# A change to a kernel

A Trainium2 kernel in Tile. Each change is traced through the code before it is run; then its result is given, and at the end why.

## The inputs

The reference program's inputs, by name, type and shape:

~~~text
L0_attn_x: float32 [4, 2048, 256]
L0_attn_weight_qkv: float32 [256, 768]
L0_attn_out_w: float32 [256, 256]
L0_attn_out_b: float32 [256]
L0_ffn_W_r: float32 [256, 256]
L0_ffn_W_k: float32 [256, 256]
L0_ffn_W_v: float32 [256, 256]
L0_ffn_mu_r: float32 [256]
L0_ffn_mu_k: float32 [256]
~~~

## The kernel

This version passes the check below.

~~~python
import concourse.bass as bass
import concourse.tile as tile
from concourse import mybir
from concourse.masks import make_identity
F32 = mybir.dt.float32
F32R = mybir.dt.float32r
F16 = mybir.dt.float16
I32 = mybir.dt.int32
AF = mybir.ActivationFunctionType
ALU = mybir.AluOpType
AX = mybir.AxisListType
B, N, D = 4, 2048, 256
P = 128
CH = 512
NCH = N // CH
QB = 256
NBLK = N // QB
NG = B * NBLK
KT = N // P
EPS = 1e-5
PSC = 32768.0
XA = 8
XB = 7
def build(tc, x, wqT, wkT, wvT, owT, out_b, w_rT, w_kT, w_vT, mu_r, mu_k, out):
    nc = tc.nc
    cp = tc.alloc_tile_pool(name="cp", bufs=1)
    pool = tc.alloc_tile_pool(name="mp", bufs=1)
    ps_s = tc.alloc_tile_pool(name="ps_s", bufs=2, space=bass.MemoryType.PSUM)
    ps_z = tc.alloc_tile_pool(name="ps_z", bufs=1, space=bass.MemoryType.PSUM)
    ps_m = tc.alloc_tile_pool(name="ps_m", bufs=2, space=bass.MemoryType.PSUM)
    def new(shape, dt, tag, name, bufs):
        return pool.tile(shape, dt, tag=tag, name=name, bufs=bufs)
    def new_m(name, shape=(P, 2, QB)):
        return ps_m.tile(list(shape), F32, tag="m", name=name)
    ident = cp.tile([P, P], F32, name="ident")
    nhalf = cp.tile([P, P], F32, name="nhalf")
    bias_bc = cp.tile([P, D], F32, name="bias_bc")
    mu_rs = cp.tile([P, 2], F32, name="mu_rs")
    mu_ks = cp.tile([P, 2], F32, name="mu_ks")
    GH = cp.tile([P, 2, D], F16, name="GH")
    GL = cp.tile([P, 2, D], F16, name="GL")
    esc = cp.tile([P, 1], F32, name="esc")
    nesc = cp.tile([P, 1], F32, name="nesc")
    ones = cp.tile([1, P], F32, name="ones")
    sm = cp.tile([P, 8], F32, name="sm")
    def pair_r(name):
        return cp.tile([P, 2, D], F32R, name=name + "H"), cp.tile([P, 2, D], F32R, name=name + "L")
    Wvo, Wr, Wk, Wv = (pair_r(n) for n in ("Wvo", "Wr", "Wk", "Wv"))
    def mm_group(out_ap, pairs):
        for i, (l, r) in enumerate(pairs):
            nc.tensor.matmul(out_ap, l, r, start=(i == 0), stop=(i == len(pairs) - 1))
    def three(a, b):
        return ((a[0], b[0]), (a[0], b[1]), (a[1], b[0]))
    X, XT, TT, PTs, DEN, Z, CARRY, AS, E = {}, {}, {}, {}, {}, {}, {}, {}, {}
    def rows(t, g, n):
        b, q = divmod(g, N // n)
        return t[b, q * n:(q + 1) * n, :].rearrange("(j p) d -> p j d", p=P)
    def stats(src, name):
        n = src.shape[1]
        st = new([P, n, 6], F32, f"st{n}", "st" + name, 2)
        mv = new([P, n, 2], F32, f"mv{n}", "mv" + name, 6)
        for j in range(n):
            nc.vector.bn_stats(st[:, j, :], src[:, j, :])
        for j in range(n):
            nc.vector.bn_aggr(mv[:, j, :], st[:, j, :])
        ve = new([P, 2, n], F32, f"ve{n}", "ve" + name, 6)
        nc.vector.tensor_scalar(ve[:, 0, :], mv[:, :, 1], EPS, None, ALU.add)
        nc.vector.tensor_scalar(ve[:, 1, :], mv[:, :, 0], -1.0, None, ALU.mult)
        rs = new([P, n], F32, f"rs{n}", "rs" + name, 6)
        nc.gpsimd.tensor_tensor(rs, ve[:, 0, :], nhalf[:, 0:n], ALU.pow)
        nm = new([P, n], F32, f"nm{n}", "nm" + name, 6)
        nc.gpsimd.tensor_tensor(nm, ve[:, 1, :], rs, ALU.mult)
        return nm, rs
    def eng(e):
        return {"dve": nc.vector, "pool": nc.gpsimd}[e]
    def norm(e, dst, src, nm, rs, j):
        if e == "act":
            nc.scalar.activation(dst, src, AF.Identity, bias=nm[:, j:j + 1], scale=rs[:, j:j + 1])
        else:
            eng(e).tensor_scalar(dst, src, rs[:, j:j + 1], nm[:, j:j + 1], ALU.mult, ALU.add)
    def half(T, g, tag):
        if g % 2 == 0:
            T[g // 2] = new([P, 4, 3, P], F16, tag, f"{tag}{g // 2}", 8)
        return T[g // 2][:, 2 * (g % 2):2 * (g % 2) + 2]
    def a_load(g):
        AS[g] = {"x": new([P, 2, D], F32, "xa", f"xa{g}", XA)}
        nc.sync.dma_start(out=AS[g]["x"], in_=rows(x, g, QB))
    def a_stats(g):
        AS[g]["st"] = stats(AS[g]["x"], f"a{g}")
    def a_norm(g, e1="pool", e2="pool"):
        S = AS[g]
        nm, rs = S["st"]
        S["X"] = half(X, g, "X")
        for j in range(2):
            norm(e1, S["X"][:, j, 0:2, :].rearrange("p a d -> p (a d)"), S["x"][:, j, :], nm, rs, j)
        for j in range(2):
            xh = S["x"][:, j, P:D]
            norm(e2, xh, xh, nm, rs, j)
    def a_split(g, e="dve"):
        Xh = AS[g]["X"]
        eng(e).tensor_tensor(Xh[:, :, 2, :], AS[g]["x"][:, :, P:D], Xh[:, :, 1, :], ALU.subtract)
    def a_tr(g):
        nc.sync.dma_start_transpose(out=half(XT, g, "XT").rearrange("p j a t -> p (j a) t"),
                                    in_=AS.pop(g)["X"].rearrange("p j a d -> p (j a d)"))
    def t_mm(g):
        js = slice(2 * (g % 2), 2 * (g % 2) + 2)
        xl, xhH, xhL = (XT[g // 2][:, js, a, :] for a in range(3))
        ps = new_m(f"tps{g}")
        for m in range(2):
            ms = slice(m * P, (m + 1) * P)
            mm_group(ps[:, m, :], [(GH[:, 0, ms], xl), (GL[:, 0, ms], xl), (GH[:, 1, ms], xhH),
                                   (GL[:, 1, ms], xhH), (GH[:, 1, ms], xhL)])
        TT[g] = ps
    def t_hi(g):
        tH = new([P, 2, QB], F16, "tH", f"tH{g}", 2)
        nc.scalar.copy(tH, TT[g])
        TT[g] = (TT[g], tH)
    def t_lo(g):
        ps, tH = TT[g]
        tL = new([P, 2, QB], F16, "tL", f"tL{g}", 2)
        nc.vector.tensor_tensor(tL, ps, tH, ALU.subtract)
        TT[g] = (tH, tL)
    def s_mm(g, i, h, s):
        tH, tL = TT[g]
        qs = slice(i * P, (i + 1) * P)
        for k in range(2):
            xl, xhH, xhL = (XT[(g // NBLK) * NCH + 2 * h + k][:, :, a, :] for a in range(3))
            mm_group(s[:, k, :], [(tH[:, 0, qs], xl), (tL[:, 0, qs], xl), (tH[:, 1, qs], xhH),
                                  (tL[:, 1, qs], xhH), (tH[:, 1, qs], xhL)])
    def pv(g, kts, cs=(0, 1)):
        if g not in Z:
            Z[g] = ps_z.tile([P, 2, 512], F32, tag="z", name=f"z{g}")
        z, PT = Z[g], PTs[g]
        for kt in kts:
            xl, xhH, xhL = (X[(g // NBLK) * NCH + kt // 4][:, kt % 4, a, :] for a in range(3))
            pH, pL = PT[:, kt // 8, kt % 8, :], PT[:, kt // 8, 8 + kt % 8, :]
            for c in cs:
                prs = ((xhH, pH), (xhH, pL), (xhL, pH)) if c else ((xl, pH), (xl, pL))
                for n, (a, p) in enumerate(prs):
                    nc.tensor.matmul(z[:, c, 0:QB], a, p, start=(kt == 0 and n == 0),
                                     stop=(kt == KT - 1 and n == len(prs) - 1))
    def hl_pair(name):
        return new([P, 2, QB], F32R, "H", "H" + name, 5), new([P, 2, QB], F32R, "L", "L" + name, 5)
    def tok_mm(ps, A, W):
        for j in range(2):
            ts = slice(j * P, (j + 1) * P)
            mm_group(ps[:, j, :], [(a[:, c, ts], w[:, c, :]) for c in range(2) for a, w in three(A, W)])
    class Block:
        def __init__(self, g):
            self.g = g
            self.q = g % NBLK
        def t(self, tag, bufs=2, dt=F32):
            return new([P, 2, QB], dt, tag, f"{tag}{self.g}_", bufs)
        def load(self):
            self.x = self.t("x", XB)
            nc.sync.dma_start(out=self.x, in_=rows(x, self.g, QB))
        def zout(self, cs=slice(0, 2)):
            if cs.start == 0:
                self.z = hl_pair(f"z{self.g}")
            (H, L), z = self.z, Z[self.g][:, cs, 0:QB]
            nc.scalar.copy(H[:, cs, :], z)
            nc.vector.tensor_tensor(L[:, cs, :], z, H[:, cs, :].bitcast(F32), ALU.subtract)
        def proj(self):
            self.ps = new_m(f"op{self.g}")
            tok_mm(self.ps, self.z, Wvo)
        def y_ln2(self):
            g = self.g
            dn = DEN[g]
            ds = new([P, 2], F32, "ds", f"ds{g}", 2)
            nc.vector.tensor_tensor(ds, dn[:, :, 0], dn[:, :, 1], ALU.add)
            nc.vector.tensor_scalar(ds, ds, PSC, None, ALU.mult)
            rd = new([P, 2], F32, "rd", f"rd{g}", 2)
            nc.vector.reciprocal(rd, ds)
            self.y = self.t("y")
            for j in range(2):
                nc.vector.scalar_tensor_tensor(self.y[:, j, :], self.ps[:, j, :], rd[:, j:j + 1], bias_bc,
                                               ALU.mult, ALU.add)
            self.st = stats(self.y, f"b{g}")
        def x1(self, ns=("act", "act"), e="pool"):
            nm, rs = self.st
            for j in range(2):
                norm(ns[j], self.y[:, j, :], self.y[:, j, :], nm, rs, j)
            eng(e).tensor_tensor(self.x, self.x, self.y, ALU.add)
        def ln3(self):
            self.st = stats(self.x, f"c{self.g}")
        def h_norm(self, ns=("act", "act")):
            nm, rs = self.st
            self.h = self.t("h")
            for j in range(2):
                norm(ns[j], self.h[:, j, :], self.x[:, j, :], nm, rs, j)
        def h_tr(self):
            self.ps = new_m(f"ht{self.g}")
            for c in range(2):
                for j in range(2):
                    nc.tensor.transpose(self.ps[:, c, j * P:(j + 1) * P], self.h[:, j, c * P:(c + 1) * P], ident)
        def h_out(self, e="pool"):
            g = self.g
            self.hT = hT = new([P, 2, QB + 1], F32, "hT", f"hT{g}", 2)
            if self.q == 0:
                nc.gpsimd.memset(hT[:, :, 0:1], 0.0)
            else:
                nc.gpsimd.tensor_copy(hT[:, :, 0:1], E[g - 1].hT[:, :, QB:QB + 1])
            nc.scalar.copy(hT[:, :, 1:QB + 1], self.ps)
            self.dd = self.t("dd", 1)
            eng(e).tensor_tensor(self.dd, hT[:, :, 1:QB + 1], hT[:, :, 0:QB], ALU.subtract)
        def mix(self, nm, mu):
            m = self.t("m" + nm, 1)
            for c in range(2):
                nc.vector.scalar_tensor_tensor(m[:, c, :], self.dd[:, c, :], mu[:, c:c + 1],
                                               self.hT[:, c, 0:QB], ALU.mult, ALU.add)
            return m
        def k_mix(self):
            self.k = self.split("k", self.mix("k", mu_ks), "dve")
        def r_mix(self):
            self.r = self.split("r", self.mix("r", mu_rs), "pool")
        def mixes(self):
            self.mk, self.mr = self.mix("k", mu_ks), self.mix("r", mu_rs)
        def split(self, nm, m, e="pool"):
            H, L = hl_pair(f"{nm}{self.g}")
            nc.scalar.copy(H, m)
            eng(e).tensor_tensor(L, m, H.bitcast(F32), ALU.subtract)
            return H, L
        def splits(self):
            self.k, self.r = self.split("k", self.mk), self.split("r", self.mr)
        def k_mm(self):
            self.ps = new_m(f"k{self.g}")
            for m in range(2):
                ms = slice(m * P, (m + 1) * P)
                mm_group(self.ps[:, m, :], [(w[:, c, ms], a[:, c, :]) for c in range(2) for w, a in three(Wk, self.k)])
        def k_act(self):
            self.ka = ka = self.t("ka", 1)
            self.kas = hl_pair(f"ka{self.g}")
            nc.scalar.activation(ka, self.ps, AF.Relu)
            nc.vector.scalar_tensor_tensor(ka, self.ps, 0.0, ka, ALU.max, ALU.mult)
            nc.scalar.copy(self.kas[0], ka)
        def k_lo(self):
            H, L = self.kas
            nc.vector.tensor_tensor(L, self.ka, H.bitcast(F32), ALU.subtract)
        def r_mm(self):
            self.ps = new_m(f"r{self.g}")
            tok_mm(self.ps, self.r, Wr)
        def r_act(self):
            self.th = self.t("th", 1)
            nc.scalar.activation(self.th, self.ps, AF.Tanh, scale=0.5)
        def o_mm(self):
            self.ps = new_m(f"o{self.g}")
            tok_mm(self.ps, self.kas, Wv)
        def y4(self):
            self.y = self.t("y4")
            nc.vector.scalar_tensor_tensor(self.y, self.th, 1.0, self.ps, ALU.add, ALU.mult)
        def ln4(self):
            self.st = stats(self.y, f"d{self.g}")
        def fin(self, **kw):
            self.x1(**kw)
        def store(self):
            nc.sync.dma_start(out=rows(out, self.g, QB), in_=self.x)
    srcs = {"wq": wqT, "wk": wkT, "wv": wvT, "ow": owT, "w_k": w_kT, "w_r": w_rT, "w_v": w_vT}
    tags = {"wq": ("mk", 1), "wk": ("mr", 1), "wv": ("h", 2), "ow": ("y", 2), "w_k": ("ka", 1), "w_r": ("th", 1),
            "w_v": ("y4", 2), "w16": ("x", XB), "wvo": ("dd", 1)}
    W = {}
    def scratch(k):
        tag, bufs = tags[k]
        W[k] = new([P, 2, D], F32, tag, "scr_" + k, bufs)
    def w_load(eng_q, *ks):
        for k in ks:
            scratch(k)
            eng_q.dma_start(out=W[k], in_=srcs[k].rearrange("(c p) d -> p c d", p=P))
    def low(k, n, copy):
        w16 = W["w16"].rearrange("p c d -> p (c d)").bitcast(F16).rearrange("p (a c d) -> p a c d", a=4, c=2)[:, n]
        copy(w16, W[k][:, :, 0:P])
        copy(W[k][:, :, 0:P], w16)
    def outer(ps, a, b):
        for c in range(2):
            mm_group(ps[:, c, :], [(a[:, e, c * P:(c + 1) * P], b[:, e, :]) for e in range(2)])
    def split_w(src, pair):
        nc.scalar.copy(pair[0], src)
        nc.vector.tensor_tensor(pair[1], src, pair[0].bitcast(F32), ALU.subtract)
    def g_scale(gps):
        gm, gb, p2, rp = (sm[:, i:i + 1] for i in range(4))
        gmx = sm[0:1, 4:5]
        nc.vector.tensor_reduce(gm, gps, AX.XY, ALU.max, apply_absolute_value=True)
        mt = new_m("mt", (1, P))
        nc.tensor.transpose(mt, gm, ident)
        yield
        nc.vector.tensor_reduce(gmx, mt, AX.X, ALU.max)
        gbp = new_m("gbp", (P, 1))
        nc.tensor.matmul(gbp, ones, gmx, start=True, stop=True)
        yield
        nc.vector.tensor_scalar(gb, gbp, 2.0 ** -100, None, ALU.max)
        nc.vector.tensor_scalar(p2.bitcast(I32), gb.bitcast(I32), 0x7F800000, None, ALU.bitwise_and)
        nc.vector.reciprocal(rp, p2)
        nc.vector.tensor_scalar(rp, rp, 64.0, None, ALU.mult)
        nc.scalar.activation(GH, gps, AF.Copy, scale=rp)
        yield
        nc.vector.scalar_tensor_tensor(GL, gps, rp, GH, ALU.mult, ALU.subtract)
        nc.vector.tensor_scalar(esc, p2, 1.0 / 1024.0, None, ALU.mult)
        nc.vector.tensor_scalar(nesc, p2, -1.0 / 1024.0, None, ALU.mult)
        yield
    def head():
        nc.gpsimd.memset(nhalf, -0.5)
        nc.scalar.activation(ones, nhalf[0:1, :], AF.Copy, scale=-2.0)
        make_identity(nc, ident)
        scratch("w16")
        w_load(nc.sync, "wq")
        w_load(nc.scalar, "wk")
        for g in range(NBLK):
            a_load(g)
        low("wq", 0, nc.scalar.copy)
        low("wk", 1, nc.scalar.copy)
        gps = new_m("gps")
        outer(gps, W["wq"], W["wk"])
        gs = g_scale(gps)
        def n1(g):
            a_norm(g, "act", "pool" if g in POOLED else "dve")
        def n2(g):
            a_split(g, "pool" if g in POOLED else "dve")
            a_tr(g)
        POOLED = (2, 4, 6)
        a_stats(0)
        a_stats(1)
        n1(0)
        a_stats(2)
        n2(0)
        n1(1)
        next(gs)
        n2(1)
        a_stats(3)
        n1(2)
        n2(2)
        next(gs)
        a_stats(4)
        n1(3)
        next(gs)
        n2(3)
        a_stats(5)
        n1(4)
        next(gs)
        t_mm(0)
        n2(4)
        a_stats(6)
        n1(5)
        t_hi(0)
        n2(5)
        a_stats(7)
        t_lo(0)
        n1(6)
        n2(6)
        n1(7)
        n2(7)
        w_load(nc.sync, "wv", "ow", "w_k", "w_r", "w_v")
        nc.sync.dma_start(out=bias_bc, in_=out_b.partition_broadcast(P))
        nc.sync.dma_start(out=mu_ks, in_=mu_k.rearrange("(c p) -> p c", p=P))
        nc.sync.dma_start(out=mu_rs, in_=mu_r.rearrange("(c p) -> p c", p=P))
        low("wv", 2, nc.scalar.copy)
        a_load(NBLK)
    def rest_1():
        scratch("wvo")
        nc.scalar.copy(W["wvo"], W["vps"])
        split_w(W["wvo"], Wvo)
    def rest_2():
        split_w(W["w_k"], Wk)
        split_w(W["w_r"], Wr)
    def rest_3():
        nc.vector.tensor_scalar(W["w_v"], W["w_v"], 0.5, None, ALU.mult)
        split_w(W["w_v"], Wv)
    def hooks(it, i):
        e0, e1, e2, e3 = (E.get(it - d) for d in (2, 3, 4, 5))
        w1, pa, ms, w3, pb, end = [], [], [], [], [], []
        def on(e, lst, *names):
            if e is not None:
                lst += [getattr(e, n) for n in names]
        if i == 0:
            on(e0, w1, "zout")
            on(e3, w1, "y4")
            on(e1, w1, "h_norm")
            on(e0, pa, "proj")
            on(e1, pa, "h_tr")
            on(e1, ms, "h_out")
            on(e0, w3, "y_ln2")
            on(e3, w3, "ln4")
            on(e2, pb, "k_mm")
        else:
            on(e2, w1, "k_act")
            on(e0, w1, "x1")
            on(e3, w1, "fin")
            on(e2, pa, "r_mm")
            on(e2, ms, "r_act")
            on(e2, w3, "k_lo")
            on(e1, w3, "mixes")
            on(e0, w3, "ln3")
            on(e2, pb, "o_mm")
            on(e1, end, "splits")
            on(e3, end, "store")
            on(E.get(it), end, "load")
            if 1 <= it < NG - 1:
                pa.insert(0, lambda: t_mm(it + 1))
                ms.insert(0, lambda: t_hi(it + 1))
                w3.insert(0, lambda: t_lo(it + 1))
        if it == 1:
            pb.append(rest_2 if i else rest_1)
        elif it == 2 and i == 0:
            pb.append(rest_3)
        b, q = divmod(it, NBLK)
        s = 2 * q + i
        for j in range(NBLK):
            g = (b + 1) * NBLK + j
            s0 = 2 * j if j < NBLK - 1 else 2 * j - 1
            for gg, s1 in ((g, s0 + (g == NBLK)), (g + NBLK, s0 + 2 * NBLK)):
                if NBLK <= gg < NG:
                    k = s - s1
                    if k == -1:
                        end.append(lambda g=gg: a_load(g))
                    elif k == 0:
                        w3.append(lambda g=gg: a_stats(g))
                    elif k == 1:
                        w1.append(lambda g=gg: a_norm(g))
                        w3.append(lambda g=gg: a_split(g))
                        end.append(lambda g=gg: a_tr(g))
        return w1, pa, ms, w3, pb, end
    def run(fs):
        for f in fs:
            f()
    class Scores:
        def __init__(self, g, i):
            self.g, self.i, self.n = g, i, f"{g}_{i}"
            if i == 0:
                E[g] = Block(g)
                PTs[g] = new([P, 2, KT, QB], F16, "PT", f"PT{g}", 2)
                DEN[g] = new([P, 2, 2], F32, "den", f"den{g}", 3)
            self.mx = new([P, 2], F32, "mx", f"mx{self.n}", 3)
            self.s, self.p, self.hl = [None] * 2, [None] * 2, [None] * 2
        def mm(self, h, pl=ps_s, tag="s"):
            self.s[h] = pl.tile([P, 2, 512], F32, tag=tag, name=f"s{self.n}_{h}")
            s_mm(self.g, self.i, h, self.s[h])
        def max(self, h):
            nc.vector.tensor_reduce(self.mx[:, h:h + 1], self.s[h], AX.XY, ALU.max)
        def bias(self):
            self.bb = new([P, 1], F32, "bb", f"bb{self.n}", 3)
            nc.vector.tensor_scalar(self.bb, self.mx[:, 0:1], self.mx[:, 1:2], nesc, ALU.max, ALU.mult)
        def exp(self, h):
            self.p[h] = new([P, 1024], F32, "p", f"p{self.n}_{h}", 3)
            nc.scalar.activation(self.p[h], self.s[h].rearrange("p a q -> p (a q)"), AF.Exp, bias=self.bb, scale=esc,
                                 accum_out=DEN[self.g][:, self.i, h:h + 1])
        def hi(self, h):
            self.hl[h] = new([P, 2, 1024], F16, "hl", f"hl{self.n}_{h}", 3)
            nc.scalar.activation(self.hl[h][:, 0, :], self.p[h], AF.Copy, scale=PSC)
        def lo(self, h):
            hl = self.hl[h]
            nc.vector.scalar_tensor_tensor(hl[:, 1, :], self.p[h], PSC, hl[:, 0, :], ALU.mult, ALU.subtract)
            nc.sync.dma_start_transpose(out=PTs[self.g][:, h, :, self.i * P:(self.i + 1) * P],
                                        in_=hl.rearrange("p a k -> p (a k)"))
    def first():
        s0, s1 = Scores(0, 0), Scores(0, 1)
        h0, h1 = hooks(0, 0), hooks(0, 1)
        s0.mm(0)
        s0.mm(1)
        t_mm(1)
        s1.mm(0, ps_z, "z")
        W["vps"] = new_m("vps")
        outer(W["vps"], W["wv"], W["ow"])
        s1.mm(1)
        s0.max(0)
        s0.max(1)
        s0.bias()
        s1.max(0)
        for h in range(2):
            s0.exp(h)
            s0.hi(h)
        t_hi(1)
        s0.lo(0)
        s1.max(1)
        s1.bias()
        s0.lo(1)
        t_lo(1)
        for h in range(2):
            s1.exp(h)
            s1.hi(h)
            s1.lo(h)
        for fs in h0 + h1:
            run(fs)
    def step(it, i):
        w1, pa, ms, w3, pb, end = hooks(it, i)
        last = (it, i) == (NG - 1, 1)
        run(w1)
        if it < NG:
            sc = Scores(it, i)
            for h in range(2):
                sc.mm(h)
                sc.max(h)
            sc.bias()
            for h in range(2):
                sc.exp(h)
                if last:
                    sc.hi(h)
                    sc.lo(h)
        run(pa)
        if 1 <= it <= NG:
            pv(it - 1, range(8 * i, 8 * i + 8))
        run(ms)
        run(w3)
        run(pb)
        if not last:
            for h in range(2):
                sc.hi(h)
                sc.lo(h)
        run(end)
    def tail():
        e27, e28, e29, e30, e31 = (E[g] for g in range(NG - 5, NG))
        mid, lo, hi = ("dve", "act"), slice(0, 1), slice(1, 2)
        g = NG - 1
        e30.zout()
        e30.proj()
        e30.y_ln2()
        e29.h_norm()
        e29.h_tr()
        e29.h_out()
        e28.k_mm()
        e28.k_act()
        e28.r_mm()
        e28.r_act()
        e28.k_lo()
        e27.y4()
        e30.x1(e="dve")
        e30.ln3()
        e27.ln4()
        pv(g, range(KT), (0,))
        e29.mixes()
        e29.splits()
        e28.o_mm()
        e27.fin()
        e27.store()
        e31.zout(lo)
        e30.h_norm(mid)
        e30.h_tr()
        pv(g, range(KT), (1,))
        e28.y4()
        e30.h_out("dve")
        e28.ln4()
        e30.k_mix()
        e30.r_mix()
        e28.fin()
        e28.store()
        e31.zout(hi)
        e31.proj()
        e31.y_ln2()
        e29.k_mm()
        e29.k_act()
        e29.r_mm()
        e29.r_act()
        e31.x1(mid, "dve")
        e31.ln3()
        e29.k_lo()
        e29.o_mm()
        e30.k_mm()
        e31.h_norm(mid)
        e31.h_tr()
        e30.k_act()
        e31.h_out("dve")
        e31.k_mix()
        e30.r_mm()
        e30.r_act()
        e30.k_lo()
        e31.r_mix()
        e31.k_mm()
        e30.o_mm()
        e29.y4()
        e31.k_act()
        e31.k_lo()
        e29.ln4()
        e31.r_mm()
        e31.r_act()
        e31.o_mm()
        e30.y4()
        e29.fin()
        e29.store()
        e30.ln4()
        e31.y4()
        e31.ln4()
        e30.fin(ns=mid)
        e30.store()
        e31.fin(ns=mid, e="dve")
        e31.store()
    with tc.manual_schedule():
        head()
        first()
        for it in range(1, NG):
            for i in range(2):
                step(it, i)
        tail()
    for pl in (ps_m, ps_z, ps_s, pool, cp):
        pl.release()
def kernel(**inputs):
    import numpy as np
    import concourse.bacc as _bacc
    from concourse.bass_utils import run_bass_kernel_spmd as _run
    a = {k[3:]: np.asarray(v) for k, v in inputs.items()}
    S = D // 4
    def roll(v, ax):
        return np.roll(v, S, axis=ax)
    def cc(v):
        return np.ascontiguousarray(v)
    wT = roll(a["attn_weight_qkv"].T, 1)
    arrays = {
        "x": cc(roll(a["attn_x"], 2)),
        "wqT": cc(wT[0:D]), "wkT": cc(wT[D:2 * D]), "wvT": cc(wT[2 * D:3 * D]),
        "owT": cc(roll(a["attn_out_w"].T, 1)),
        "out_b": cc(roll(a["attn_out_b"], 0)),
        "w_rT": cc(roll(roll(a["ffn_W_r"].T, 0), 1)),
        "w_kT": cc(roll(roll(a["ffn_W_k"].T, 0), 1)),
        "w_vT": cc(roll(roll(a["ffn_W_v"].T, 0), 1)),
        "mu_r": cc(roll(a["ffn_mu_r"], 0)),
        "mu_k": cc(roll(a["ffn_mu_k"], 0)),
    }
    nc = _bacc.Bacc("TRN2", target_bir_lowering=False, num_devices=1)
    ins = {}
    feed = {}
    for k, v in arrays.items():
        ins[k] = nc.dram_tensor(f"in_{k}_dram", v.shape, mybir.dt.from_np(v.dtype), kind="ExternalInput").ap()
        feed[f"in_{k}_dram"] = v
    out = nc.dram_tensor("out_0_dram", (B, N, D), F32, kind="ExternalOutput").ap()
    with tile.TileContext(nc) as tc:
        build(tc, out=out, **ins)
    r = _run(nc, [feed], core_ids=[0])
    return np.ascontiguousarray(np.roll(r.results[0]["out_0_dram"], -S, axis=2))
~~~

## The check

Each version is built for the chip and then run in the instruction-level simulator with its race detector on. The run must end, and the outputs must be finite and agree with the reference within bounds. A version can fail by a data race, a semaphore race, a deadlock, NaN or inf, wrong values, a read of memory that it has not written, or a refusal by the build. The simulator fills memory that was never written with NaN and refuses most reads of bytes that still belong to an earlier tile. Tile gives a tile its slot at its first write; tiles of one tag take their slots in the order in which the code first writes them, while other ready work may be reordered; a deadlock over slots is found when the kernel is built.

## Change 1, to the kernel above

~~~diff
--- before.py
+++ after.py
@@ -140,7 +140,7 @@
                     nc.tensor.matmul(z[:, c, 0:QB], a, p, start=(kt == 0 and n == 0),
                                      stop=(kt == KT - 1 and n == len(prs) - 1))
     def hl_pair(name):
-        return new([P, 2, QB], F32R, "H", "H" + name, 5), new([P, 2, QB], F32R, "L", "L" + name, 5)
+        return new([P, 2, QB], F32R, "H", "H" + name, 6), new([P, 2, QB], F32R, "L", "L" + name, 6)
     def tok_mm(ps, A, W):
         for j in range(2):
             ts = slice(j * P, (j + 1) * P)
@@ -438,7 +438,7 @@
             self.bb = new([P, 1], F32, "bb", f"bb{self.n}", 3)
             nc.vector.tensor_scalar(self.bb, self.mx[:, 0:1], self.mx[:, 1:2], nesc, ALU.max, ALU.mult)
         def exp(self, h):
-            self.p[h] = new([P, 1024], F32, "p", f"p{self.n}_{h}", 3)
+            self.p[h] = new([P, 1024], F32, "p", f"p{self.n}_{h}", 2)
             nc.scalar.activation(self.p[h], self.s[h].rearrange("p a q -> p (a q)"), AF.Exp, bias=self.bb, scale=esc,
                                  accum_out=DEN[self.g][:, self.i, h:h + 1])
         def hi(self, h):
@@ -509,71 +509,71 @@
         mid, lo, hi = ("dve", "act"), slice(0, 1), slice(1, 2)
         g = NG - 1
         e30.zout()
+        pv(g, range(KT), (0,))
         e30.proj()
         e30.y_ln2()
-        e29.h_norm()
+        e29.h_norm(mid)
         e29.h_tr()
-        e29.h_out()
+        e29.h_out("dve")
         e28.k_mm()
+        e27.y4()
+        e31.zout(lo)
         e28.k_act()
+        pv(g, range(KT), (1,))
+        e30.x1(mid, "dve")
+        e30.ln3()
+        e28.k_lo()
+        e27.ln4()
+        e29.k_mix()
         e28.r_mm()
         e28.r_act()
-        e28.k_lo()
-        e27.y4()
-        e30.x1(e="dve")
-        e30.ln3()
-        e27.ln4()
-        pv(g, range(KT), (0,))
-        e29.mixes()
-        e29.splits()
         e28.o_mm()
-        e27.fin()
-        e27.store()
-        e31.zout(lo)
-        e30.h_norm(mid)
-        e30.h_tr()
-        pv(g, range(KT), (1,))
-        e28.y4()
-        e30.h_out("dve")
-        e28.ln4()
-        e30.k_mix()
-        e30.r_mix()
-        e28.fin()
-        e28.store()
         e31.zout(hi)
         e31.proj()
         e31.y_ln2()
+        e27.fin()
+        e27.store()
+        e29.r_mix()
+        e30.h_norm(mid)
+        e30.h_tr()
+        e30.h_out("dve")
         e29.k_mm()
         e29.k_act()
+        e31.x1(mid, "dve")
+        e31.ln3()
+        e28.y4()
+        e28.ln4()
+        e30.k_mix()
+        e29.k_lo()
         e29.r_mm()
         e29.r_act()
-        e31.x1(mid, "dve")
-        e31.ln3()
-        e29.k_lo()
+        e31.h_norm(mid)
         e29.o_mm()
+        e30.r_mix()
         e30.k_mm()
-        e31.h_norm(mid)
+        e30.k_act()
         e31.h_tr()
-        e30.k_act()
         e31.h_out("dve")
+        e28.fin()
+        e28.store()
         e31.k_mix()
+        e30.k_lo()
         e30.r_mm()
         e30.r_act()
-        e30.k_lo()
         e31.r_mix()
+        e30.o_mm()
         e31.k_mm()
-        e30.o_mm()
+        e31.k_act()
         e29.y4()
-        e31.k_act()
         e31.k_lo()
+        e31.r_mm()
+        e31.o_mm()
         e29.ln4()
-        e31.r_mm()
-        e31.r_act()
-        e31.o_mm()
-        e30.y4()
         e29.fin()
         e29.store()
+        e30.y4()
         e30.ln4()
+        e31.r_act()
         e31.y4()
         e31.ln4()
         e30.fin(ns=mid)
~~~

### Trace

1. The diff, hunk by hunk.
   - `hl_pair`: tags "H" and "L" go from 5 to 6 slots each, [P,2,256] fp32r.
   - `exp`: tag "p" goes from 3 slots to 2, [P,1024] fp32.
   - `tail`: the calls for blocks 27 to 31 are reordered. Both `pv(g, ...)` halves move earlier. `h_norm`, `h_out` and `x1` take "dve" or `mid` arguments. `mixes`/`splits` of 29 become `k_mix`/`r_mix`. `e30.o_mm()` moves above `e31.k_mm()`, `e31.k_act()` moves above `e29.y4()`, and `e31.r_act()` moves below `e30.ln4()`. This touches PSUM tags "m" (2 slots) and "z" (1), and SBUF tags "H", "L", "th" (1), "ka" (1), "dd" (1), "hT" (2), "mk"/"mr" (1), "y4" (2).

2. Space. "H" and "L" grow by 2 × 2048 = 4096 bytes per partition, and "p" shrinks by 1024 × 4 = 4096. The sum is unchanged. PSUM pools are untouched: 2 × 2 + 2 + 2 × 1 = 8 banks.

3. Does "p" with two slots stall the loop? In `step`, `exp(0)` and `exp(1)` take both slots, and `hi`/`lo` of each half follow in the same step. The next step's `exp(0)` comes later in the code than the last reader `lo(0)`. In `first`, `s0.lo(0)` and `s0.lo(1)` both precede `s1.exp(0)`. In the last step `hi(h)` and `lo(h)` follow each `exp(h)`. Two slots are enough.

4. "z". `e30.zout()` reads Z[30] before `pv(g, range(KT), (0,))` first writes Z[31]. `z[:, c, 0:QB]` with rows of 512 fp32 puts c = 0 and c = 1 in different 2 KiB banks, so `e31.zout(lo)` beside the c = 1 matmuls does not share a bank. `e31.zout(hi)` stands after the second `pv`. The `start` flag of c = 1 clears written-bits only in its own bank, as the Trainium skill's PSUM page states for a zero region.

5. "H" in the tail. Entering live: k28, r28. Then in order: z30, z31, ka28, k29, r29, ka29, k30, r30, ka30, k31, r31, ka31. The seventh of the run, r29, needs k28's slot at worst, and `e28.k_mm()` has read it. ka29 needs r28 (`e28.r_mm()` earlier), k30 needs z30, r30 needs z31 (`e31.proj()` earlier), ka30 needs ka28, k31 needs k29, r31 needs r29, and ka31 needs ka29; each reader stands earlier. "L" differs only where `k_lo` follows another `k_mix`; ka31's L follows `e30.k_mm()`, k30's reader. Enough slots.

6. One-slot SBUF tags. dd29 is last read by `e29.r_mix()`, before `e30.h_out("dve")`; dd30 by `e30.r_mix()`, before `e31.h_out("dve")`. ka28 to ka31: each `k_lo` precedes the next `k_act`. The new "dve" operands are all SBUF fp32 tiles, legal there. "th" is left for step 8.

7. "m", two slots. Entering live: o27.
   - op30 is read by `y_ln2`, ht29 by `h_out`, and k28 waits in the second slot; then `e27.y4()` frees o27.
   - r28, then o28 (held to `e28.y4()`), op31, ht30 and k29 pass through the other slot. `e28.y4()` frees o28.
   - r29, then o29, held to `e29.y4()`. k30, ht31 and r30 pass through the other slot, each read by its `k_act`, `h_out` or `r_act`.
   - `e30.o_mm()` takes that slot: o30, held to `e30.y4()`.
   - `e31.k_mm()` now makes `new_m("k31")` with both slots held by o29 and o30. Which releases first? o29's only reader is `e29.y4()`, and o30's is the later `e30.y4()`.

8. Can `e29.y4()` run while `e31.k_mm()` waits? It is a VectorE instruction: `nc.vector.scalar_tensor_tensor(self.y, self.th, 1.0, self.ps, ...)`. Directly ahead of it now stands `e31.k_act()`, whose VectorE line `nc.vector.scalar_tensor_tensor(ka, self.ps, 0.0, ka, ALU.max, ALU.mult)` reads k31 from PSUM. In code order VectorE waits for k31, TensorE's k31 matmuls wait for o29's slot, and that slot waits for `e29.y4()` behind it on VectorE. That closes a ring.

   "th" gives a second ring. `e30.r_act()` writes th30 into the only slot while th29 is unread until `e29.y4()`. On ScalarE, the Relu of `e31.k_act()` stands behind `e30.r_act()`; the VectorE line of `k_act` needs that Relu's `ka`; and `e29.y4()` stands behind that line.

9. Was this already so before the change? The old order was `e31.k_mm()`, `e30.o_mm()`, `e29.y4()`, `e31.k_act()`. There o30's slot and th30's slot also waited for `e29.y4()`, but VectorE ahead of it held only `e30.k_lo()` and the `r_mix` of 31. `k_lo` needs the ka30 copy issued before `e30.r_act()`, and the mix needs `hT`/`dd` from earlier. So `e29.y4()` could run, and both waits ended. The swap of `e31.k_act()` above `e29.y4()` is what closes both rings.

10. Could reordering open them? `e29.y4()` itself has its inputs, and "y4" has a free slot after `e27.fin()`. A scheduler that lifted it above `k_act` would escape. The tail is traced inside `with tc.manual_schedule():`, whose implementation is not printed; its name indicates that each engine keeps the written order. The Trainium skill's PSUM page gives VectorE and ScalarE strict FIFO queues, so once issued in this order nothing overtakes.

11. The rest of the tail. `e31.o_mm()` wants a slot while o30 and r31 are live. `e30.y4()` frees o30, and VectorE ahead of it (`ln4` and `fin` of 29) needs nothing from o31. `e31.r_act()` needs th30 freed by `e30.y4()`, which precedes it. No further ring there.

12. Weighing. Space, "p", "H"/"L", "z" and operand legality close. The slot rings at `e31.k_mm()` and `e30.r_act()` both run through `e31.k_act()` placed before `e29.y4()`; with written order kept on each engine they are certain, and a slot deadlock is met during the build. The remaining doubt is whether the scheduler may lift `e29.y4()`. The forecast is a deadlock.

Verdict before the run: it deadlocks (chance of passing: 17 in 100).

### Result

The version deadlocked.

~~~text
DeadlockException: Deadlock detected!
Tile o30_11178 (needed by I-11179, InstMatmult from kernel.py::51) is waiting for a slot of tag 'm' of pool 'ps_m' (bufs=2); all of that tag's slots are held by o29_11095, r30_11156.
Tile th30__11169 (needed by I-11170, InstActivation from kernel.py::244) is waiting for a slot of tag 'th' of pool 'mp' (bufs=1); all of that tag's slots are held by th29__11090.
If the tiles on a line above must be live at the same time, raise bufs= for their tag or give some of them another tag.
  line 621, in kernel: with tile.TileContext(nc) as tc:
~~~

## Trying a fix

Step 8 found this, in its second ring: th30 waits for th29, which `e29.y4()` reads behind `e31.k_act()`. Hence r30 stays unread and, with o29, holds both 'm' slots, so o30 waits already ahead of k31. A repair can put `e29.y4()` before `e31.k_act()`.

~~~diff
--- before.py
+++ after.py
@@ -564,6 +564,6 @@
         e30.o_mm()
         e31.k_mm()
+        e29.y4()
         e31.k_act()
-        e29.y4()
         e31.k_lo()
         e31.r_mm()
~~~

With o29 and th29 ready, `e29.y4()` no longer stands behind a reader of k31. It frees th29 and o29; th30 and o30 follow, `e30.r_act()` frees r30, and k31 gets that slot. Then r31 takes k31's slot and o31 takes o30's after `e30.y4()`. The tag "y4" has a free slot after `e27.fin()`. No count or space total changes. The remaining risk is a fault in the reordered tail that the deadlock hid; a pass is likely. Chance of passing: 90 in 100.

The patched version gave wrong values.

~~~text
output 0 (4, 2048, 256): relative error 2.316e-02 (under 2e-2 is asked for); farthest at (3, 1834, 169): -4.425464630126953 for -6.551114082336426
~~~

### A second try, on top of the first

The deadlock is gone; the first cause held, and a fault that it hid now shows. The farthest element, (3, 1834, 169), lies in rows 1792 to 2047 of the last batch, which is block 31. In the tail, `e31.r_mm()` sets `self.ps` to r31, but `e31.o_mm()` follows at once and sets `self.ps` to o31. The later `e31.r_act()` therefore takes Tanh of o31, and r31 is never read. The change set this off by moving `e31.r_act()` below `e31.o_mm()`. A repair can let `r_act` read r31 before `self.ps` is replaced. Moving `e31.o_mm()` below `e31.r_act()` does so and keeps the late place that the change gave `r_act`. Blocks 28 to 30 call `r_act` between `r_mm` and `o_mm`.

~~~diff
--- before.py
+++ after.py
@@ -568,5 +568,4 @@
         e31.k_lo()
         e31.r_mm()
-        e31.o_mm()
         e29.ln4()
         e29.fin()
@@ -575,4 +574,5 @@
         e30.ln4()
         e31.r_act()
+        e31.o_mm()
         e31.y4()
         e31.ln4()
~~~

Tanh then reads r31, and `e31.y4()` reads o31, as in the other blocks. The matmuls of o31 stay the last on TensorE, so the written order on each engine is unchanged. Slots hold: `e30.y4()` frees o30 and th30, so th31 and o31 can both be placed, and no ring forms. No tile, count or space total changes. A small risk remains of another wrong operand in the tail; the other `self.ps` uses recount correctly. Chance of passing: 95 in 100.

The patched version passed the check.

The pass confirms both patches together: the slot ring is open and block 31's Tanh reads r31. It cures both faults and leaves nothing merely quieted; the second patch was not run without the first, nor was any version run on a chip. It gives up two placements of the change, `e31.k_act()` ahead of `e29.y4()` and `e31.o_mm()` directly after `e31.r_mm()`. The first try's "a pass is likely" was wrong. So was its "o31 takes o30's after `e30.y4()`": in that version only its own matmuls used r31, so o31 did not have to wait for o30's slot.

## Why change 1 failed

Two rules decide the case, both from the code. Tag "th" has one slot (`self.th = self.t("th", 1)`), and the old tile's reader in `y4` frees it, so that reader may not stand, on its engine, behind work that needs the next `r_act`. In the kernel before the change `e29.y4()` preceded `e31.k_act()`, and VectorE could reach it.

The second is the meaning of `self.ps`. `r_mm` and `o_mm` each bind a new tile to it, and `r_act` and `y4` read whichever is bound when they are called. With `o_mm` ahead of `r_act`, the code itself asks for Tanh of o31. Tile orders the accesses to the tiles it is given, so it can only order that wrong read correctly. Before the change `e31.r_act()` stood between the two. The deadlock stopped the build first and hid this.

On a chip. The build stops while the instructions are being ordered, so no program exists and nothing reaches a chip.

The trace in hindsight. The forecast of a deadlock was right, and step 8's second ring, through "th", decided it. Step 7 is false at "k30, ht31 and r30 pass through the other slot": r30 stays. So `e30.o_mm()` does not "takes that slot" either, the two slots are held by o29 and r30 and not by "o29 and o30", and step 8's first ring starts one tile late. Step 12's "slot rings at `e31.k_mm()`" repeats this: the "m" wait is at `e30.o_mm()`.

Step 10 guessed from the name `manual_schedule`; the stop shows that no reordering lifted `e29.y4()`. Step 11 counts `fin` of 29 among VectorE's work; with its default arguments it runs on ScalarE and GpSimd, which leaves that step's conclusion on rings unchanged.

The trace missed the second fault. Step 1 noted that `e31.r_act()` moved, and step 11 asked only when th30 and a PSUM slot come free, not which tile `self.ps` holds by then. It counted r31 as live, though no call was left that read it. The patched version has neither fault.

To carry over. When a hand-ordered Tile kernel is reordered, check for each tag that no reader of the tile whose slot a new tile must take stands, on its own engine, behind an instruction that needs the new tile's writer or anything queued after that writer on its engine. A tag with one slot is the tightest case. Carry that stall into the PSUM slot count before passing a tile through. Then follow each reused attribute, such as `self.ps`, in call order: every call that is to read one binding through the attribute must come before the next call that binds it again.
